# A change to a kernel

A Trainium2 kernel in Tile. Each change is traced through the code before it is run; then its result is given, and at the end why.

## The inputs

From the reference program:

~~~python
kernel_name = 'mk_adaln_d4_jaxref_r8_23a7aa'
~~~

The reference program's inputs, by name, type and shape:

~~~text
L0_attn_x: float32 [16, 256, 128]
L0_attn_wqkv: float32 [3072, 128]
L0_attn_wo: float32 [128, 1024]
L0_attn_q_norm_w: float32 [64]
L0_attn_k_norm_w: float32 [64]
L0_ffn_Wg: float32 [8, 128]
L0_ffn_W1: float32 [8, 256, 128]
L0_ffn_b1: float32 [8, 256]
L0_ffn_W2: float32 [8, 256, 128]
L0_ffn_b2: float32 [8, 256]
L0_ffn_W3: float32 [8, 128, 256]
L0_ffn_b3: float32 [8, 128]
L0_c: float32 [16, 128]
L0_wmod: float32 [128, 768]
L1_attn_emb_weight: float32 [32, 16]
L1_attn_qkv_w: float32 [3072, 128]
L1_attn_o_w: float32 [128, 1024]
L1_ffn_Wq: float32 [128, 128]
L1_ffn_bq: float32 [128]
L1_ffn_Wk: float32 [128, 128]
L1_ffn_bk: float32 [128]
L1_ffn_Wv: float32 [128, 128]
L1_ffn_bv: float32 [128]
L1_ffn_Wo: float32 [128, 128]
L1_ffn_bo: float32 [128]
L1_ffn_gW: float32 [128, 8]
L1_ffn_gb: float32 [8]
L1_ffn_W1: float32 [8, 128, 256]
L1_ffn_b1: float32 [8, 256]
L1_ffn_W2: float32 [8, 256, 128]
L1_ffn_b2: float32 [8, 128]
L1_ffn_ln1_g: float32 [128]
L1_ffn_ln1_b: float32 [128]
L1_ffn_ln2_g: float32 [128]
L1_ffn_ln2_b: float32 [128]
L1_c: float32 [16, 128]
L1_wmod: float32 [128, 768]
L2_attn_qw: float16 [128, 128]
L2_attn_kw: float16 [128, 128]
L2_attn_vw: float16 [128, 128]
L2_attn_ow: float16 [128, 128]
L2_ffn_gate_w: float32 [16, 128]
L2_ffn_gate_b: float32 [16]
L2_ffn_We1: float32 [16, 128, 64]
L2_ffn_be1: float32 [16, 64]
L2_ffn_We2: float32 [16, 64, 128]
L2_ffn_be2: float32 [16, 128]
L2_ffn_We3: float32 [16, 128, 64]
L2_ffn_be3: float32 [16, 64]
L2_ffn_ws1: float32 [128, 128]
L2_ffn_bs1: float32 [128]
L2_ffn_ws2: float32 [128, 128]
L2_ffn_bs2: float32 [128]
L2_ffn_ws3: float32 [128, 128]
L2_ffn_bs3: float32 [128]
L2_c: float32 [16, 128]
L2_wmod: float32 [128, 768]
L3_attn_W_qkv: float32 [128, 384]
L3_attn_b_qkv: float32 [384]
L3_attn_W_out: float32 [128, 128]
L3_attn_b_out: float32 [128]
L3_ffn_W_r: float32 [128, 128]
L3_ffn_W_k: float32 [128, 128]
L3_ffn_W_v: float32 [128, 128]
L3_ffn_mu_r: float32 [128]
L3_ffn_mu_k: float32 [128]
L3_c: float32 [16, 128]
L3_wmod: float32 [128, 768]
~~~

## The kernel

This version passes the check below. Parts that the changes do not touch are left out, as marked.

~~~python
from contextlib import ExitStack, nullcontext
import numpy as np
import concourse.bass as bass
import concourse.tile as tile
from concourse import mybir
from concourse._compat import with_exitstack
F32 = mybir.dt.float32
F16 = mybir.dt.float16
I32 = mybir.dt.int32
BF16 = mybir.dt.bfloat16
F32R = mybir.dt.float32r
AF = mybir.ActivationFunctionType
# ... lines 13 to 17 left out
B, T = 16, 256
NT = B * T
BLK = 512
NBLK = NT // BLK
# ... lines 22 to 25 left out
NPIECE = (2 * HALF + 8 * (PIECE - 1)) // PIECE
# ... lines 27 to 36 left out
        at = sum(p.shape[1] for p in parts)
# ... lines 38 to 153 left out
        self.kernel, self.engine = kernel, engine
# ... lines 155 to 162 left out
class _Kernel:
    def __init__(self, ctx, tc, t, out):
        self.ctx, self.tc, self.nc, self.t, self.out = ctx, tc, tc.nc, t, out
# ... lines 166 to 171 stand in the diff
        self.holds, self.tick, self.scattered = {}, 0, -1
        self.lists_on = False
        self.dve, self.act, self.gps = (_InOrder(self, e) for e in (tc.nc.vector, tc.nc.scalar, tc.nc.gpsimd))
    def pool(self, name, bufs, space=None, ctx=None):
        kw = {} if space is None else {"space": space}
# ... lines 177 to 183 left out
    def evac(self, out, in_):
        self.turn += 1
        if self.turn % 2:
# ... lines 187 to 193 left out
    def ordered(self, ins):
        if self.strict:
# ... lines 196 to 202 left out
    def load(self, name, pool, tag=None, dtype=F32, queue=None):
        src = self.t[name]
        s = pool.tile(list(src.shape), dtype, tag=tag or name, name="w_" + name)
# ... lines 206 to 240 left out
    def modulations(self, pool):
# ... lines 242 to 259 left out
        ab = pool.tile([P, 8, B], F32, tag="mod_ab", name="mod_ab")
# ... lines 261 to 266 stand in the diff
            pass
# ... lines 268 to 273 stand in the diff
        self.dve.tensor_sub(xc, src, ps)
        sq = self.ln.tile([P, BLK], F32, tag="ln_sq", name="ln_sq")[:, :n]
# ... lines 276 to 281 stand in the diff
        self.act.activation(sq, sq, AF.Exp, scale=-0.5)
        yield
        (self.dve if self.lists_on else self.gps).tensor_mul(xc, xc, sq)
        out.append(xc)
        yield
        yield
    def modulated(self, blk, l, half, dst):
        for _ in self.modulated_steps(blk, l, half, dst):
            pass
    def modulated_steps(self, blk, l, half, dst):
        out = []
        yield from self.normed_steps(self.x[:, blk * BLK : (blk + 1) * BLK], out)
        n = out[0]
        m = self.mods[l]
        for i in range(2):
            b = 2 * blk + i
            d = dst(b)
            src = n[:, i * T : (i + 1) * T]
            if len(d.shape) == 3:
                src = src.rearrange("p (g s) -> p g s", s=d.shape[2])
            self.dve.tensor_scalar(
                d, src, m[:, 3 * half + 1, b : b + 1], m[:, 3 * half, b : b + 1], ALU.mult, ALU.add
            )
    def add_scaled(self, b, ps, gate):
# ... lines 306 to 312 stand in the diff
            b, g, qc = u // 8, u % 8 // 2, u % 2
            d = D[b]
            nk = (qc + 1) * P if causal else T
            S = self.big().rearrange("p (h k) -> p h k", k=T)[:, :, :nk]
            if causal:
                for j in range(2):
                    o = S[:, 2 * j : 2 * j + 2, nk - P :]
                    self.mm(o, self.ident16, bc(self.below16.unsqueeze(1), [P, 2, P]), skip_group_check=True)
            for ci in range(2):
                for j in range(2):
                    r = slice(64 * j, 64 * j + 64)
                    self.mm(
                        S[:, 2 * j + ci],
                        d["qT"][r, 2 * g + ci, qc * P : (qc + 1) * P],
                        d["kT"][r, 2 * g + ci, :nk],
                        start=not causal and ci == 0,
                        skip_group_check=True,
                    )
            e = self.att.tile([P, 4, T], F32, tag="E", name="E", bufs=3)[:, :, :nk]
            return u, e, maxima(g, qc, S, e)
        def exps(u, e, found):
            tot = self.sm.tile([P, 4], F32, tag="sm_tot", name="sm_tot", bufs=4)
            Z, neg, scale = found
            for i in range(4):
                self.act.activation(e[:, i], Z[:, i], AF.Exp, bias=neg[:, i : i + 1], scale=scale, accum_out=tot[:, i : i + 1])
            E[u] = e, tot
        def weights(u):
            e, tot = E[u]
            inv = self.sm.tile([P, 4], F32, tag="sm_inv", name="sm_inv", bufs=4)
            self.dve.reciprocal(inv, tot)
            (self.dve if mid and u >= units - 15 else self.gps).tensor_mul(e, e, bc(inv.unsqueeze(2), list(e.shape)))
        def turn(u):
            b, qc = u // 8, u % 2
            d = D[b]
            e, _ = E.pop(u)
# ... lines 348 to 353 stand in the diff
                for i in range(4):
                    self.turned(ps[:, i * P : (i + 1) * P], e[:, i, kc * P : (kc + 1) * P])
                self.copy(not causal or qc == 0, d["PT"][kc][:, :, qc * P - first : (qc + 1) * P - first], ps.rearrange("p (h q) -> p h q", q=P))
        def products(b, g, PT):
            d = D[b]
            if g == 0:
                d["attT"] = self.att.tile([P, 8, T], F32, tag="attT", name="attT", bufs=1)
            ps = self.bank()
            for ci in range(2):
                for kc in range(2):
                    q0 = kc * P if causal else 0
                    for j in range(2):
                        h = 2 * (2 * g + ci) + j
                        o = ps[64 * j : 64 * j + 64, ci * T : (ci + 1) * T]
                        self.mm(o[:, q0:], d["v"][kc][:, 64 * h : 64 * h + 64], PT[kc][:, 2 * j + ci, :], start=kc == 0, stop=kc == 1)
            self.copy(g % 2 == 0, d["attT"][:, 2 * g : 2 * g + 2, :], ps.rearrange("p (c q) -> p c q", q=T))
            if g == 3:
                held.append(lambda: project(b))
        def project(b):
            ps = self.bank()
            attT = D.pop(b)["attT"]
# ... lines 375 to 380 stand in the diff
        for s in range(-lead, units + self.AHEAD + 1):
            before(s)
            now, held = held, []
            early(s)
            u = s - self.AHEAD
            if 0 <= u < units:
                turn(u)
                if u % 2:
                    held.append(lambda b=u // 8, g=u % 8 // 2, PT=D[u // 8]["PT"]: products(b, g, PT))
            behind(s)
            if not mid and 0 <= s - 1 < units:
                weights(s - 1)
            found = scores(s) if 0 <= s < units else None
            if not mid and found:
                exps(*found)
            if mid and 0 <= s - 1 < units:
                weights(s - 1)
            for f in now:
                f()
            if mid:
                mid(s)
            if mid and found:
                exps(*found)
            after(s)
        while held:
            now, held = held, []
            for f in now:
                f()
        self.strict = self.strict_all = False
    def copy(self, vector, out, in_):
        (self.dve.tensor_copy if vector else self.act.copy)(out, in_)
    def layer0_attn(self):
# ... lines 413 to 415 left out
        wo = self.load("a0_o", self.w, tag="wo")
# ... lines 417 to 423 left out
        with ExitStack() as ctx:
            self.ps_one = self.pool("ps_three", 3, PSUM, ctx=ctx)
            first = ExitStack()
# ... lines 427 to 449 left out
            hbs, D, others, turns = {}, {}, [], {}
            def norm(blk):
                hb = hbs[blk] = two.tile([P, BLK], F32, tag="hb", name="hb")
# ... lines 453 to 455 left out
            def rotate(r):
                b, s, a, n = r // 8, r % 8 // 4, r % 4 // 2, r % 2
                if r % 8 == 0:
                    D[b] = {k: two.tile([P, 8, T], F32, tag=k, name=k) for k in ("qT", "kT")}
                    D[b]["v"] = [two.tile([P, 1024], F32, tag=f"v{i}", name=f"v{i}") for i in range(2)]
                dst = D[b]["kT" if a else "qT"][:, 4 * n : 4 * n + 4, s * P : (s + 1) * P]
# ... lines 462 to 466 left out
            def early(s):
                turn_on(s + 9)
                turn_on(s + 12)
            def behind(s):
                turn_on(s + 12)
            def mid(s):
# ... lines 473 to 478 left out
                    self.list_zeros(self.w.tile([P, 4 * BLK], F32, tag="m3", name="zeros")[:, :BLK])
# ... lines 480 to 487 left out
            def after(s):
                turn_on(s + 11)
                b, i = divmod(s + 5, 8)
                if s % 2 and 0 <= b < B:
                    n, t = divmod(i // 2, 2)
                    self.values(tokens(b, t), n, wqkv, D[b]["v"][t])
                if s % 16 == 9 and s // 16 + 2 < NBLK:
                    others.append(norm(s // 16 + 2))
                if s == 8:
                    self.list_tables(self.l0)
                if s % 16 == 4 and s >= 20:
                    self.later.append(self.lists0(s // 16 - 1))
                self.advance()
                for g in others:
                    next(g, None)
            def maxima(g, qc, S, e):
# ... lines 504 to 573 left out
        at = pool.tile([P, n], F32, tag="t_at", name="t_at")
# ... lines 575 to 596 left out
    def list_tables(self, pool):
        self.in_pieces, self.listed_halves, self.tailed = False, 0, 0
        self.tails_begun = self.halves_done = self.summed = 0
        room = self.w.tile([P, 4 * BLK], F32, tag="m2", name="list_room")
        self.list_rows = self.w.tile([P, 4, BLK], F32, tag="m1", name="list_rows")
        at = 0
        def take(n):
            nonlocal at
            at += n
            return room[:, at - n : at]
# ... lines 607 to 615 left out
        self.list_z, self.behind = eight(), take(NPIECE * 8).rearrange("p (k e) -> p k e", e=8)
        self.comb1 = take(NTILE * 8).rearrange("p (t e) -> p t e", e=8)
        for h in range(2):
            self.hots.append(eight())
            self.two_w.append(two())
            self.place.append(two())
            self.origin.append(pool.tile([P, 2, 16], I32, tag=f"origin{h}", name=f"origin{h}"))
            self.piece.append(pool.tile([P, 2, NPIECE], I32, tag=f"piece{h}", name=f"piece{h}"))
            ends = pool.tile([P, 8], F32, tag=f"ends{h}", name=f"ends{h}")
            self.dve.tensor_copy(ends, self.first8)
            self.ends.append(ends)
        self.room_left = room[:, at:]
    def listed(self, blks, src, chosen, pool):
        half, t0 = divmod(4 * blks[0], 16)
# ... lines 630 to 635 stand in the diff
        for t in range(n):
            self.mm(
# ... lines 638 to 641 left out
                yield True
        at = pool.tile([P, n, 8], F32, tag="l_at", name="l_at")
        self.dve.scalar_tensor_tensor(at, pv[:, :n], float(P), bc(ends.unsqueeze(1), [P, n, 8]), ALU.mult, ALU.add)
        self.dve.scalar_tensor_tensor(ends, pv[:, n], float(P), ends, ALU.mult, ALU.add)
        yield
        z = self.list_z[:, :, :n]
        for i in range(2):
            self.dve.tensor_mul(z[:, i], H[:, i], at)
        yield
        place = self.place[half][:, :, ts]
        self.dve.tensor_reduce(place, z, AX.X, ALU.add)
# ... lines 653 to 658 stand in the diff
            if not self.strict_all:
                yield True
# ... lines 661 to 663 left out
            for t in range(4):
                for i in range(2):
                    while self.scattered == self.tick:
# ... lines 667 to 670 left out
        if blks[-1] % 4 == 3:
            yield from self.pieces(half, pool)
    def pieces(self, half, pool):
# ... lines 674 to 678 left out
        yield from self.pause()
# ... lines 680 to 683 left out
        behind = self.behind
        uptos = bc(upto.unsqueeze(1), [P, NPIECE, 8])
        self.dve.tensor_tensor(behind, bc(self.numbers.unsqueeze(2), [P, NPIECE, 8]), uptos, ALU.is_ge)
        e = pool.tile([P, NPIECE], F32, tag="p_e", name="p_e")
        self.dve.tensor_reduce(e, behind, AX.X, ALU.add)
        yield from self.pause()
        self.dve.tensor_mul(behind, behind, uptos)
        at = pool.tile([P, NPIECE], F32, tag="p_at", name="p_at")
        self.dve.tensor_reduce(at, behind, AX.X, ALU.max)
# ... lines 693 to 697 left out
        yield from self.pause()
        self.dve.scalar_tensor_tensor(tab[:, 0], e, float(HALF), at, ALU.mult, ALU.add)
        self.dve.tensor_scalar(tab[:, 1], e, float(P), None, ALU.mult)
        self.dve.tensor_copy(self.piece[half], tab)
        yield
        self.dve.tensor_sub(n, upto, n)
        self.dve.scalar_tensor_tensor(n, n, float(PIECE), self.first8, ALU.mult, ALU.subtract)
        z = self.list_z
        for i in range(2):
            self.dve.tensor_mul(z[:, i], self.hots[half][:, i], bc(n.unsqueeze(1), [P, 16, 8]))
        yield from self.pause()
        o = pool.tile([P, 2, 16], F32, tag="p_o", name="p_o")
        self.dve.tensor_reduce(o, z, AX.X, ALU.add)
        self.dve.tensor_add(o, o, self.place[half])
        self.dve.tensor_copy(self.origin[half], o)
        self.listed_halves += 1
    def piece_value(self, half, k, n, most):
        return self.nc.values_load(
            self.piece[half][0:1, k, n : n + 1], engines=[mybir.EngineType.SP], min_val=0, max_val=most,
            skip_runtime_bounds_check_because="an expert is at most 7, and its piece lies within its list's room",
# ... lines 718 to 738 left out
    def experts(self, n, begin, hidden, out, tail, sides):
        N, todo, tails = NBLK * n, [], list(sides)
        self.strict = True
        for i in range(N + 2):
            if i < N:
                blk, c = divmod(i, n)
                if c == 0:
                    begin(blk)
                todo.append((blk, c, hidden(blk, c)))
# ... lines 748 to 757 left out
        self.strict = False
# ... lines 759 to 763 left out
    def layer0_ffn(self):
        nc = self.nc
        b3 = self.load("f0_b3", self.w)
        N = 6 * P + 4
        room = self.w.tile([P, 4 * BLK], F32, tag="m3", name="f0_room")
# ... lines 769 to 811 left out
    def lists0(self, blk):
# ... lines 813 to 825 left out
        half, t0 = divmod(4 * blks[0], 16)
# ... lines 827 to 846 left out
        yield from self.listed(blks, lambda k: self.h0_of[k], c, pool)
    def layer1_attn(self):
# ... lines 849 to 851 left out
        wo = self.load("a1_o", self.w, tag="wo")
        with ExitStack() as ctx:
# ... lines 854 to 860 left out
            def norm(blk):
                while self.tailed <= blk:
                    self.advance()
                hb = hbs[blk] = two.tile([P, BLK], F32, tag="hb", name="hb")
                yield from self.modulated_steps(blk, 1, 0, lambda b: hb[:, (b % 2) * T : (b % 2 + 1) * T])
            def prepare(b, d):
                d["qT"] = two.tile([P, 8, T], F32, tag="qT", name="qT")
                d["kT"] = two.tile([P, 8, T], F32, tag="kT", name="kT")
                d["v"] = [two.tile([P, 1024], F32, tag=f"v{s}", name=f"v{s}") for s in range(2)]
# ... lines 870 to 882 stand in the diff
                neg = self.sm.tile([P, 4], F32, tag="sm_neg", name="sm_neg", bufs=4)
# ... lines 884 to 889 left out
            D, ready, norms = {}, {}, {}
            def run(g):
                for _ in g:
                    pass
            def before(s):
                b, i = divmod(s, 8)
                if i == 0 and b < B:
                    run(ready.pop(b))
                    if b % 2 == 0 and b + 2 < B:
                        norms[b // 2 + 1] = norm(b // 2 + 1)
                    if b + 1 < B:
                        if b % 2 == 1:
                            run(norms.pop((b + 1) // 2))
                        D[b + 1] = {}
                        ready[b + 1] = prepare(b + 1, D[b + 1])
            def after(s):
                if s == 8 * B - 24:
                    self.later.append(inner())
                self.advance()
                for g in list(norms.values()) + list(ready.values()):
                    next(g, None)
            self.wi = self.load("i1_w", self.w, tag="small")
            self.parts8_dram = self.pool("parts8", 3, DRAM)
            def inner():
                hb = self.h1
                for _ in self.modulated_steps(0, 1, 1, lambda b: hb[:, (b % 2) * T : (b % 2 + 1) * T]):
                    yield True
                parts = self.w.tile([P, 2, 2, BLK], F32R, tag="m3", name="first_parts")
                for _ in self.projected8(self.wi, hb, parts):
                    yield True
# ... lines 920 to 926 stand in the diff
        nc = self.nc
# ... lines 928 to 940 left out
    def relative_bias(self, bias):
        for h in range(NH):
            row = self.rel[h : h + 1, 0, P - 1 : P]
            src = bass.AP(tensor=row.tensor, offset=row.offset, ap=[[510, P], [1, 384]])
            self.nc.sync.dma_start(out=bias[h // 4][:, h % 4, :], in_=src)
    LEAD = 3
    def spaces8(self, pool, nt, ctx):
# ... lines 948 to 952 left out
        for n in range(2):
# ... lines 954 to 957 left out
            self.v8.append(v)
            m = pool.tile([P, nt, 2, 8], F32, tag=f"m8_{n}", name=f"m8_{n}")
            r = pool.tile([P, nt, 2, 16], F32R, tag=f"r8_{n}", name=f"r8_{n}")
            self.m8.append((m, r))
        self.q8 = []
        for n in range(3):
# ... lines 964 to 967 left out
            self.q8.append(q)
# ... lines 969 to 974 left out
    def parts8_steps(self, out, src, bias=None):
        nc = self.nc
        hi = out[:, 0]
        if bias is None:
            self.act.copy(hi, src)
            yield
            self.gps.tensor_sub(out[:, 1], src, hi.bitcast(F32))
        else:
            self.act.activation(hi, src, AF.Identity, bias=bias)
# ... lines 984 to 989 stand in the diff
            yield
# ... lines 991 to 996 left out
    def spread8(self, u):
# ... lines 998 to 1000 left out
        src = parts.rearrange("(c r) x t -> r c x t", r=16)
        for s in range(4):
            for a, of in enumerate((s // 2, 2 + s % 2)):
                if u == 0 and a:
                    self.nc.scalar.dma_start(out=out.bitcast(F32)[s::8, a], in_=src[:, :, of, tok])
                else:
                    self.moved(out.bitcast(F32)[s::8, a], src[:, :, of, tok])
        d["q"], d["k"] = out[:, 0], out[:, 1]
    def unit8(self, parts, hb, at, tok, wv, bias):
        self.units8.append(dict(parts=(parts, tok), hb=hb[:, tok], wv=wv, dst=at[:, tok], bias=bias, whole=(hb, at)))
    def attend8(self, group, prepare, finish, scale, causal=False, qmask=None):
# ... lines 1012 to 1014 left out
        first = then = [(c, t) for c in range(4) for t in ((1, 0) if causal else (0, 1))]
        per = len(first)
        units = group * NBLK
        U = self.units8 = []
        sides = []
        ready = {}
        held, behind = [], []
        self.fine = True
        def step(g):
            try:
                next(g)
                return True
# ... lines 1027 to 1034 stand in the diff
                run(ready.pop(blk))
                if blk + 1 < NBLK:
# ... lines 1037 to 1055 left out
        def values(u):
            d = U[u]
            pv = self.bank()
            for t in range(nt):
                self.mm(pv[:, t * P : (t + 1) * P], d["hb"][:, t * P : (t + 1) * P], d["wv"])
            for t in range(nt):
                self.act.copy(self.v8[u % 2][:, t, :, :8], pv[:, t * P : (t + 1) * P].rearrange("p (h d) -> p h d", d=8))
        def weighted(u, C, E):
            d = U[u]
            out = self.bank()[:, :NQ]
            for t in range(nt):
                q0 = t * P if causal else 0
# ... lines 1068 to 1079 left out
            if C == 3:
                sides.append(leave(u))
        def leave(u):
            d = U[u]
            a = self.att.tile([P, nt, NH, 8], F32, tag="a8", name="a8", bufs=1)
            for t in range(nt):
                ps = self.bank()
                for ci in range(4):
                    self.turned(ps[:, ci * P : (ci + 1) * P], d["oT"][:, ci, t * P : (t + 1) * P])
                o = ps.rearrange("p (h d) -> p h d", d=32)
# ... lines 1090 to 1096 stand in the diff
            if d["bias"] is None:
                self.act.copy(d["dst"], back[:, :NQ])
            else:
                self.act.activation(d["dst"], back[:, :NQ], AF.Identity, bias=d["bias"])
            yield
            if u % group == group - 1:
                yield from finish(u // group, *d["whole"])
        self.strict = self.pinned = True
        lead = per + self.LEAD
        cycle = -lead
        ready[0] = prepare(0)
        for cycle in range(-lead, units * per):
            mx, ex = cycle + lead, cycle
            mu, mt = divmod(mx, per)
            eu, et = divmod(ex, per)
            live_m, live_e = mu < units, ex >= 0
# ... lines 1113 to 1115 left out
            if live_e and et == 0 and eu + 2 < units:
                spread(eu + 2)
            if live_m:
                c, t = first[mt]
                nk = (t + 1) * P if causal else NQ
# ... lines 1121 to 1126 left out
                if qmask is not None:
                    for r in range(2):
                        self.mm(Sm[:, r, :, nk - P : nk], self.ident16, bc(qmask.unsqueeze(1), [P, 2, P]), skip_group_check=True)
                for n in range(2):
                    for r in range(2):
                        rows = slice(64 * r, 64 * r + 60)
                        q, k = d["q"][rows, 2 * c + n, t * P : (t + 1) * P], d["k"][rows, 2 * c + n, :nk]
                        self.mm(Sm[:, r, n, :nk], q, k, start=qmask is None and n == 0, skip_group_check=True)
            if live_e:
                xc, xt = then[et]
                q0 = xt * P if causal else 0
# ... lines 1138 to 1147 left out
            if live_e:
                E = e["E", xt] = self.att.tile([P, 2, 2, NQ], F32, tag="E8", name="E8", bufs=4)
                self.act.activation(E[:, :, :, q0:], Se[:, :, :, q0:], AF.Exp, scale=scale)
                if causal:
                    D = E[:, :, :, q0 : q0 + P].rearrange("p r n q -> p (r n) q")
                    self.gps.affine_select(D, D, [[0, 4], [1, P]], ALU.is_ge, 0.0, base=0, channel_multiplier=-1)
            if live_m and mt == per - 1:
                halved_maxima(mu)
            now, held = held, []
            for f in now:
                f()
            if live_m and mt == per - 1:
# ... lines 1160 to 1174 stand in the diff
            run(g)
        self.fine = self.pinned = False
        self.settle()
        self.strict = False
    def layer1_ffn(self):
# ... lines 1180 to 1183 left out
        m = self.mods[1]
# ... lines 1185 to 1195 left out
        with ExitStack() as ctx:
            one = self.pool("f1_one", 1, ctx=ctx)
# ... lines 1198 to 1203 stand in the diff
                yield
# ... lines 1205 to 1209 left out
                half, t0 = divmod(4 * blks[0], 16)
# ... lines 1211 to 1214 left out
                yield from self.top1_steps([], c, n, 8, one, "t1", drop=True, m=w[:, 0, ts], hot=H[:, 0, ts])
                yield
                yield from self.top1_steps([], c, n, 8, one, "t2", m=w[:, 1, ts], hot=H[:, 1, ts])
# ... lines 1218 to 1222 left out
                yield from self.listed(blks, lambda blk: xf[:, blk * BLK : (blk + 1) * BLK], c, one)
            with ExitStack() as c2:
# ... lines 1225 to 1227 left out
                self.spaces8(solo, 2, c2)
                def prepare(blk):
# ... lines 1230 to 1235 stand in the diff
                    else:
                        hb, parts = self.h1, self.first_parts
                    at = two.tile([P, BLK], F32, tag="at", name="at", bufs=3)
# ... lines 1239 to 1244 stand in the diff
                    self.dve.scalar_tensor_tensor(r, ps, self.v("i1_bo"), hb, ALU.add, ALU.add)
                    yield
                    out = []
                    yield from self.normed_steps(r, out)
# ... lines 1249 to 1251 left out
                    self.later.append(gates(blk))
                self.attend8(2, prepare, finish, 8**-0.5)
            sums = self.w.tile([P, 4, BLK], F32, tag="m3", name="list_sums")
            got = sums[:, 2:, :].rearrange("p a (b j d) -> p (a b) j d", j=2, d=P)
# ... lines 1256 to 1261 stand in the diff
                self.dve.tensor_add(acc, xb, y)
                yield
                found = []
                for _ in self.normed_steps(acc, found):
# ... lines 1266 to 1273 left out
                self.tailed += 1
# ... lines 1275 to 1287 left out
            self.later.append(self.first2(two))
            self.sparse("f1_W", [W[:, i] for i in range(5)], [got[:, i] for i in range(4)], hidden, 2 * P, two, ps_in, tail)
    def sparse(self, name, W, got, hidden, second, two, ps_in, tail):
        nc = self.nc
        U = [{} for _ in range(2 * NPIECE)]
        def fetch(n):
            d, (half, k) = U[n], divmod(n, NPIECE)
# ... lines 1295 to 1304 left out
        def turn(n):
            d = U[n]
            ps = ps_in.tile([P, BLK], F32, tag="in", name="ps_in")
            for j in range(2):
                self.turned(ps[:, j * P : (j + 1) * P], d["r"][:, j])
            d["x"] = two.tile([P, 2 * P], F32, tag="l_x", name="l_x")
            nc.vector.tensor_copy(d["x"], ps[:, : 2 * P])
# ... lines 1312 to 1325 left out
        self.strict = self.in_pieces = True
        N = 2 * NPIECE
        for n in range(-2, N + 2):
            if n + 2 < N:
                fetch(n + 2)
            if 0 <= n < N:
                turn(n)
# ... lines 1333 to 1336 left out
            if n == NPIECE + 1:
                self.halves_done = 1
                self.later.append(tail(0))
            for _ in range(3):
                self.advance()
# ... lines 1342 to 1344 left out
        if self.tails_begun == 4:
            self.later.append(tail(4))
        self.strict = False
    def list_sums(self, blk, comb, b2, wT, acc, tail):
        half, t0 = divmod(4 * blk, 16)
        while self.summed < blk - 1:
# ... lines 1351 to 1361 left out
        if blk + 1 < 4 * self.halves_done:
# ... lines 1363 to 1373 stand in the diff
        for i in range(2):
            for t in range(4):
# ... lines 1376 to 1379 left out
                if t == 1:
                    yield from self.pause()
# ... lines 1382 to 1385 left out
        self.summed = blk + 1
    def advance(self, held=False):
        left = []
        self.tick += 1
        for g in self.later:
            try:
                if not held or self.holds.get(g):
                    self.holds[g] = next(g)
                left.append(g)
            except StopIteration:
                self.holds.pop(g, None)
        self.later = left
    def settle(self):
        while any(self.holds.get(g) for g in self.later):
            self.advance(True)
    def first2(self, pool):
        while self.tailed < 1:
# ... lines 1403 to 1406 left out
        room = self.w.tile([P, 6 * P + BLK], F32, tag="wo", name="a2_w32")
        w, hb = self.w2, self.hb2 = room[:, : 6 * P], room[:, 6 * P :]
        self.dve.tensor_copy(w, w16)
        yield True
        for _ in self.modulated_steps(0, 2, 0, lambda b: hb[:, (b % 2) * T : (b % 2 + 1) * T]):
            yield True
        parts = pool.tile([P, 2, 2, BLK], F32R, tag="parts", name="parts")
        for _ in self.turned8(w, hb, parts, pool):
            yield True
        self.first_parts = self.stored8(parts)
    def layer2_attn(self):
# ... lines 1418 to 1420 left out
        with ExitStack() as ctx:
            two = self.pool("a2_two", 2, ctx=ctx)
            one = self.pool("a2_one", 1, ctx=ctx)
            self.ln = self.att = two
# ... lines 1425 to 1435 stand in the diff
                else:
                    hb, parts = self.hb2, self.first_parts
                at = two.tile([P, BLK], F32, tag="at", name="at", bufs=3)
# ... lines 1439 to 1444 stand in the diff
                    b = 2 * blk + i
                    self.add_scaled(b, ps[:, i * T : (i + 1) * T], self.mods[2][:, 2, b : b + 1])
                self.later.append(self.gates2(blk))
# ... lines 1448 to 1450 left out
    def turned8(self, w, hb, parts, pool):
        nc = self.nc
# ... lines 1453 to 1458 stand in the diff
                z, o = (x.rearrange("p (b t) -> p b t", t=T) for x in (ps, t))
                self.dve.tensor_mul(o, z, bc(self.c("sin2" if s else "cos2").unsqueeze(1), [P, 2, T]))
                turned.append(t)
# ... lines 1462 to 1464 left out
            yield from self.parts8_steps(parts[:, a], turned[0])
# ... lines 1466 to 1477 left out
    def gates2(self, blk):
        one = self.f2_one
        h = self.h2[:, blk * BLK : (blk + 1) * BLK]
# ... lines 1481 to 1486 stand in the diff
        yield from self.gate_softmax(g, 4, 16, one)
# ... lines 1488 to 1499 left out
        yield from self.top1_steps(found, gq, 4 * n, 4, one, "q1", drop=True)
        yield
        m1 = found[-1][0]
        m2 = one.tile([P, 4 * n], F32, tag="q2_m", name="q2_m")
# ... lines 1504 to 1507 left out
        yield from self.top1_steps(found, gs, n, 4, one, "k1", drop=True)
        yield
        k1 = found[-1][1]
        yield from self.top1_steps(found, gs, n, 4, one, "k2")
# ... lines 1512 to 1520 left out
        yield from self.top1_steps(found, g, n, 16, one, "t1", drop=True)
        h1 = found[-1][1]
        yield
        yield from self.top1_steps(found, g, n, 16, one, "t2")
        h2 = found[-1][1]
        yield
        self.dve.tensor_add(h1, h1, h2)
# ... lines 1528 to 1533 stand in the diff
            for i, tag in enumerate(("g_sc", "g_cp")):
# ... lines 1535 to 1544 left out
    def layer2_ffn(self):
# ... lines 1546 to 1551 left out
        with ExitStack() as ctx:
# ... lines 1553 to 1586 left out
            def hidden(blk, k):
# ... lines 1588 to 1592 left out
                hb = h[:, blk * BLK : (blk + 1) * BLK]
# ... lines 1594 to 1644 left out
        self.act.activation(dst, src, AF.Identity, bias=m[:, 3 * half, b : b + 1], scale=m[:, 3 * half + 1, b : b + 1])
# ... lines 1646 to 1650 left out
        xc = self.ln.tile([P, BLK], F32, tag="ln_xc", name="ln_xc")[:, :n]
# ... lines 1652 to 1670 left out
        for n, (dst, k) in enumerate(((self.k3, "a3_bk"), (self.v3, "a3_bv"))):
# ... lines 1672 to 1717 left out
    def layer3(self):
        self.tables()
        m = self.mods[3]
        with ExitStack() as ctx:
# ... lines 1722 to 1727 left out
            sides = []
# ... lines 1729 to 1740 left out
            def scores(u, c):
                d = U[u]
                k0, k1 = parts(u)[c]
                n = k1 - k0
                p = d["p", c] = two.tile([P, 8, T], F32, tag="qk", name="qk")
                self.dve.scalar_tensor_tensor(
                    p[:, :n], bc(d["q"].unsqueeze(1), [P, n, T]), self.v("a3_bq"), self.k3[:, k0:k1, :], ALU.add, ALU.mult
                )
# ... lines 1749 to 1763 left out
            def exps(u):
                d, n = U[u], u + 1
                S = d.pop("S")[:, :n, :]
                top = self.sm.tile([P, C], F32, tag="top3", name="top3")
                self.dve.tensor_reduce(top, S.rearrange("p k c -> p c k"), AX.X, ALU.max)
                e = d["E"] = two.tile([P, B, C], F32, tag="E3", name="E3")
                self.dve.tensor_sub(e[:, :n], S, bc(top.unsqueeze(1), [P, n, C]))
                self.act.activation(e[:, :n], e[:, :n], AF.Exp, scale=8**-0.5)
            def weights(u):
                e, n = U[u]["E"], u + 1
                tot = self.sm.tile([P, C], F32, tag="tot3", name="tot3")
                self.dve.tensor_reduce(tot, e[:, :n].rearrange("p k c -> p c k"), AX.X, ALU.add)
                self.dve.reciprocal(tot, tot)
                self.gps.tensor_mul(e[:, :n], e[:, :n], bc(tot.unsqueeze(1), [P, n, C]))
# ... lines 1778 to 1884 left out
    for step in STEPS:
# ... lines 1886 to 1901 left out
~~~

## The check

Each version is built for the chip and then run in the instruction-level simulator with its race detector on. The run must end, and the outputs must be finite and agree with the reference within bounds. A version can fail by a data race, a semaphore race, a deadlock, NaN or inf, wrong values, a read of memory that it has not written, or a refusal by the build. The simulator fills memory that was never written with NaN and refuses most reads of bytes that still belong to an earlier tile. Tile gives a tile its slot at its first write; tiles of one tag take their slots in the order in which the code first writes them, while other ready work may be reordered; a deadlock over slots is found when the kernel is built.

## Change 1, to the kernel above

~~~diff
--- before.py
+++ after.py
@@ -166,6 +166,7 @@
         self.turn = 0
         self.fine = self.pinned = False
         self.last_moved = None
+        self.left = None
         self.strict = self.strict_all = False
         self.later = []
         self.h0_of = {}
@@ -261,6 +262,16 @@
         nc.vector.tensor_mul(ab, ga, sg)
         nc.vector.scalar_tensor_tensor(ga, ab, 0.25, sg, ALU.max, ALU.mult)
         self.mods = [m[:, l] for l in range(4)]
+    BESIDE = 1.6
+    def room(self, us):
+        while self.left is not None and self.left < us / 2:
+            yield
+        if self.left is not None:
+            self.left -= us
+    def unbounded(self, f):
+        left, self.left = self.left, None
+        f()
+        self.left = left
     def normed(self, src):
         out = []
         for _ in self.normed_steps(src, out):
@@ -268,6 +279,7 @@
         return out[0]
     def normed_steps(self, src, out):
         n = src.shape[-1]
+        yield from self.room(0.9)
         ps = self.bank()[:, :n]
         self.mm(ps, self.c("mean"), src)
         xc = self.ln.tile([P, BLK], F32, tag="ln_xc", name="ln_xc")[:, :n]
@@ -276,6 +288,7 @@
         self.act.activation(sq, xc, AF.Square)
         yield
         yield
+        yield from self.room(0.9)
         ps = self.bank()[:, :n]
         self.mm(ps, self.c("mean"), sq)
         self.act.activation(sq, ps, AF.Ln, bias=self.eps5)
@@ -306,7 +319,7 @@
         xb = self.x[:, b * T : (b + 1) * T]
         self.dve.scalar_tensor_tensor(xb, ps, gate, xb, ALU.mult, ALU.add)
     AHEAD = 2
-    def attend64(self, D, wo, gates, causal, maxima, after, before=None, early=None, behind=None, mid=None, lead=0):
+    def attend64(self, D, wo, gates, causal, maxima, after, before=None, early=None, behind=None, mid=None, lead=0, pairs=False):
         units = B * 8
         held, E = [], {}
         def scores(u):
@@ -348,6 +361,7 @@
             if qc == 0:
                 first = [0, P if causal else 0]
                 d["PT"] = [self.att.tile([P, 4, T - f], F32, tag=f"PT{kc}", name=f"PT{kc}") for kc, f in enumerate(first)]
+                d.setdefault("PTs", []).append(d["PT"])
             for kc in range(qc + 1 if causal else 2):
                 first = kc * P if causal else 0
                 ps = self.bank()
@@ -375,6 +389,35 @@
             for ch in range(8):
                 self.mm(ps[:, :T], wo[:, ch * P : (ch + 1) * P], attT[:, ch, :], start=ch == 0, stop=ch == 7)
             self.add_scaled(b, ps[:, :T], gates[:, b : b + 1])
+        if pairs:
+            self.strict = True
+            for p in range(units // 2 + 2):
+                s = 2 * p
+                before(s)
+                if 0 <= s - 2 < units:
+                    weights(s - 2)
+                after(s)
+                now, held = held, []
+                for f in now:
+                    f()
+                if 0 <= s - 1 < units:
+                    weights(s - 1)
+                after(s + 1)
+                for u in (s - 3, s - 2):
+                    if 0 <= u < units:
+                        turn(u)
+                for u in (s, s + 1):
+                    if u < units:
+                        exps(*scores(u))
+                u = s - 3
+                if 0 <= u < units:
+                    products(u // 8, u % 8 // 2, D[u // 8]["PTs"].pop(0))
+            while held:
+                now, held = held, []
+                for f in now:
+                    f()
+            self.strict = False
+            return
         none = lambda s: None
         before, early, behind = before or none, early or none, behind or none
         self.strict, self.strict_all = True, mid is not None
@@ -630,6 +673,7 @@
         n = 4 * len(blks)
         ts = slice(t0, t0 + n)
         H, ends = self.hots[half][:, :, ts], self.ends[half]
+        yield from self.room(0.13 * (n + 1))
         ps = self.bank()
         pv = ps[:, : 8 * (n + 1)].rearrange("p (t e) -> p t e", e=8)
         self.mm(pv[:, :n], self.prefix, chosen, start=True, stop=False, skip_group_check=True)
@@ -653,6 +697,7 @@
         idx = pool.tile([P, 2, n], I32, tag="l_i", name="l_i", bufs=2)
         self.dve.tensor_copy(idx, place)
         for k, blk in enumerate(blks):
+            yield from self.room(0.5)
             ps = self.bank()
             for t in range(4):
                 self.turned(ps[:, t * P : (t + 1) * P], src(blk)[:, t * P : (t + 1) * P])
@@ -870,13 +915,14 @@
                 h = hbs[b // 2][:, b % 2 * T : (b % 2 + 1) * T]
                 for c0 in range(0, 8, 2):
                     for a, dst, scale in ((0, d["qT"], -0.125), (1, d["kT"], 1.0)):
+                        n = c0 + a
                         ps = self.bank()
                         for ch in range(2):
                             o = a * 1024 + (c0 + ch) * P
                             self.mm(ps[:, ch * T : (ch + 1) * T], wqkv[:, o : o + P], h)
                         nc.scalar.activation(dst[:, c0 : c0 + 2, :], ps.rearrange("p (c q) -> p c q", q=T), AF.Copy, scale=scale)
-                        if a == 1:
-                            s, n = divmod(c0 // 2, 2)
+                        if n >= 4:
+                            s, n = divmod(n - 4, 2)
                             self.values(h[:, s * P : (s + 1) * P], n, wqkv, d["v"][s])
                         yield
             def maxima(g, qc, S, e):
@@ -920,7 +966,7 @@
                 self.first_parts = self.stored8(parts)
             D[0] = {}
             ready[0] = prepare(0, D[0])
-            self.attend64(D, wo, self.mods[1][:, 2, :], False, maxima, after, before=before)
+            self.attend64(D, wo, self.mods[1][:, 2, :], False, maxima, after, before=before, pairs=True)
             self.settle()
         self.f0.close()
     def relative_values(self, pool):
@@ -984,6 +1030,7 @@
             self.dve.scalar_tensor_tensor(out[:, 1], src, bias, hi.bitcast(F32), ALU.add, ALU.subtract)
     def projected8(self, w, hb, parts):
         for a, bias in enumerate(("i1_bq", "i1_bk")):
+            yield from self.room(0.9)
             ps = self.bank()
             self.mm(ps, w[:, a * P : (a + 1) * P], hb)
             yield from self.parts8_steps(parts[:, a], ps, self.v(bias))
@@ -1027,8 +1074,10 @@
             except StopIteration:
                 return False
         def run(g):
-            while step(g):
-                pass
+            def all_of_it():
+                while step(g):
+                    pass
+            self.unbounded(all_of_it)
         def spread(u):
             blk, i = divmod(u, group)
             if i == 0:
@@ -1090,7 +1139,11 @@
                 inv = self.sm.tile([P, NH, 1], F32, tag="inv8", name="inv8")
                 self.dve.reciprocal(inv, o[:, :, 8:9])
                 self.dve.tensor_mul(a[:, t], o[:, :, :8], bc(inv, [P, NH, 8]))
-                yield
+            if self.left is not None:
+                self.left -= 1.1
+            yield
+            yield
+            yield from self.room(0.3)
             back = self.bank()
             for t in range(nt):
                 self.turned(back[:, t * P : (t + 1) * P], a[:, t].rearrange("p h d -> p (h d)"))
@@ -1160,15 +1213,17 @@
                 held.append(lambda u=mu: less_maxima(u))
             if live_e and et == 0:
                 held.append(lambda u=eu: values(u))
+            self.left = 0.0 if behind else self.BESIDE - 0.5 * len(now)
+            sides = [g for g in sides if step(g)]
             for g in ready.values():
                 step(g)
-            sides = [g for g in sides if step(g)]
             self.advance()
             now, behind = behind, []
             for f in now:
                 f()
             if live_e and et % nt == nt - 1:
                 behind.append(lambda u=eu, C=xc, E=[e.pop(("E", t)) for t in range(nt)]: weighted(u, C, E))
+        self.left = None
         for f in held + behind:
             f()
         for g in sides:
@@ -1198,6 +1253,8 @@
             gb = one.tile([P, 8], F32, tag="gb", name="gb")
             nc.gpsimd.dma_start(out=gb, in_=self.t["f1_gb"].to_broadcast([P, 8]))
             def gates(blk):
+                yield
+                yield from self.room(0.6)
                 self.block_logits(xf[:, blk * BLK : (blk + 1) * BLK], wg, 8, comb[:, 4 * blk : 4 * blk + 4, :], gb)
                 yield
                 yield from self.gate_softmax(comb[:, 4 * blk : 4 * blk + 4, :], 4, 8, one)
@@ -1230,6 +1287,7 @@
                     if blk:
                         hb = two.tile([P, BLK], F32, tag="hb", name="hb", bufs=3)
                         yield from self.modulated_steps(blk, 1, 1, lambda b: hb[:, (b % 2) * T : (b % 2 + 1) * T])
+                        yield
                         parts = self.w.tile([P, 2, 2, BLK], F32R, tag="m3", name="parts")
                         yield from self.projected8(wi, hb, parts)
                         parts = self.stored8(parts)
@@ -1239,6 +1297,7 @@
                     for i in range(2):
                         self.unit8(parts, hb, at, slice(i * T, (i + 1) * T), wi[:, 2 * P : 3 * P], self.v("i1_bv"))
                 def finish(blk, hb, at):
+                    yield from self.room(0.9)
                     ps = self.bank()
                     self.mm(ps, wi[:, 3 * P :], at)
                     r = two.tile([P, BLK], F32, tag="r", name="r")
@@ -1256,6 +1315,7 @@
             def tail(blk):
                 acc = sums[:, blk % 2, :]
                 yield from self.list_sums(blk, comb, b2, self.h1[:8, :], acc, tail)
+                yield from self.room(0.5)
                 y = self.sums_turned(acc)
                 yield True
                 xb = xf[:, blk * BLK : (blk + 1) * BLK]
@@ -1363,11 +1423,13 @@
             self.later.append(tail(blk + 1))
         for _ in range(9 if self.in_pieces else 2):
             yield
+        yield from self.room(0.5)
         ps = self.bank()
         for t in range(4):
             self.turned(ps[:8, t * P : (t + 1) * P], comb[:, 4 * blk + t, :])
         self.act.copy(wT, ps[:8, :])
         yield
+        yield from self.room(1.0)
         ps = self.bank()
         for t in range(4):
             self.mm(ps[:, t * P : (t + 1) * P], wT[:, t * P : (t + 1) * P], b2, skip_group_check=True)
@@ -1425,11 +1487,14 @@
             self.spaces8(one, 2, ctx)
             below = self.half_copy(one, "below")
             def prepare(blk):
-                while self.tailed <= blk:
-                    self.advance()
+                def tails():
+                    while self.tailed <= blk:
+                        self.advance()
+                self.unbounded(tails)
                 if blk:
                     hb = two.tile([P, BLK], F32, tag="hb", name="hb", bufs=3)
                     yield from self.modulated_steps(blk, 2, 0, lambda b: hb[:, (b % 2) * T : (b % 2 + 1) * T])
+                    yield
                     parts = self.w.tile([P, 2, 2, BLK], F32R, tag="wqkv", name="parts")
                     yield from self.turned8(w, hb, parts, two)
                     parts = self.stored8(parts)
@@ -1439,6 +1504,7 @@
                 for i in range(2):
                     self.unit8(parts, hb, at, slice(i * T, (i + 1) * T), w[:, 4 * P : 5 * P], None)
             def finish(blk, hb, at):
+                yield from self.room(0.9)
                 ps = self.bank()
                 self.mm(ps, w[:, 5 * P :], at)
                 for i in range(2):
@@ -1453,6 +1519,7 @@
         for a in range(2):
             turned = []
             for s in range(2):
+                yield from self.room(0.9)
                 ps = self.bank()
                 self.mm(ps, w[:, (2 * a + s) * P : (2 * a + s + 1) * P], hb)
                 t = pool.tile([P, BLK], F32, tag=f"rot{s}", name=f"rot{s}", bufs=2 - s)
@@ -1481,6 +1548,7 @@
         yield
         yield from self.modulated_steps(blk, 2, 1, lambda b: h[:, b % 2 * T : (b % 2 + 1) * T])
         yield
+        yield from self.room(0.6)
         g = self.comb2[:, 4 * blk : 4 * blk + 4, :]
         self.block_logits(h, self.wg2, 16, g)
         yield
@@ -1528,6 +1596,7 @@
         self.dve.tensor_mul(orig, h1, orig)
         for b in range(blk - 3, blk + 1):
             yield
+            yield from self.room(0.5)
             ps = self.bank()
             for i in range(4):
                 self.turned(ps[:16, i * P : (i + 1) * P], self.comb2[:, 4 * b + i, :])
~~~

### Trace

1. The hunks, in order.
 - `self.left`, `BESIDE`, `room`, `unbounded`: Python build-time state only; no memory.
 - `normed_steps`: `room(0.9)` before each of its two `self.bank()` calls (tags `ln_xc`, `ln_sq`).
 - `attend64`: a `pairs` argument, a list `d["PTs"]`, and a second loop taking two units a trip (tags `E`, `PT0/PT1`, `attT`, `sm_*`).
 - `listed`: `room` before the two bank takes.
 - layer 1 `prepare`: the `values` calls move to loop steps 4 to 7 (tags `v0`, `v1`); layer 1 passes `pairs=True`.
 - `projected8`, `turned8`, `finish` twice, `gates`, `tail`, `list_sums`, `gates2`: `room` before a bank.
 - `run` and the wait on `self.tailed`: wrapped in `unbounded`.
 - `leave`: both turns in one step, two yields, `room(0.3)`.
 - `attend8` loop: sets `left`, steps `sides` before `ready`, sets None at the end. One more `yield` in each `prepare` given to `attend8`.

2. E slots in the pair loop: does `bufs=3` suffice? In a middle trip s=10, E holds 7, 8, 9. `weights(8)` and `weights(9)` come first, then `turn(7)` and `turn(8)` pop and read their tiles. Then `scores(10)` and `scores(11)` with `exps` write two. Live afterwards: 9, 10, 11. Three tiles, and both releases precede the new writes in code order. On the first trip only 0 and 1 are written. At s=128, `turn(125)` and `turn(126)` run; at s=130, `turn(127)`. `range(66)` reaches s=130, so no unit is missed.

3. Does the pair loop read the right PT? At s=4, `turn(1)` fills the q half 1 of PT from unit 0; `turn(2)` has qc=0, so it makes a new `d["PT"]` and appends it. `products(0, 0, D[0]["PTs"].pop(0))` takes the first one. At s=10, `turn(7)` uses D[0], `turn(8)` uses D[1], and `products` pops D[0]'s last. Two PT generations are live. The old loop also ran `turn(u)` of the next pair before the held `products`, so its schedule already needed two slots; the pool line is left out, but that need is unchanged.

4. attT with `bufs=1`: `products(0, 3)` at s=10 appends `project(0)`; at s=12 the `for f in now` runs it before `products(1, 0)` of unit 9 writes a new attT. Release precedes the write. For b=15, `products` runs at s=130 and `while held` runs `project(15)`. `D.pop(b)` comes after the last use of that D.

5. v slots: does `prepare(b+1)` write v while b-1 still needs it? The last read of v of b-1 is `products(b-1, 3)` for unit 8b-1, at trip s=8b+2, after both `after` calls. `prepare(b+1)` gets steps 0 and 1 at s=8b, 2 and 3 at s=8b+2, and 4 at s=8b+4. With `n = c0 + a`, values start at n=4, so the first v write follows that `products`. `divmod(n - 4, 2)` yields (0,0), (0,1), (1,0), (1,1): all four parts are written. `run(ready.pop(b))` finishes any rest before `scores(8b)`. qT and kT of b-1 were last read by `scores(8b-1)` at trip 8b-2, before step 0. `after(104)` is still called since both s and s+1 are passed, so `inner` starts.

6. Engines and waits in the pair loop: `strict` is set and cleared, `strict_all` stays false. No new operand kind appears; GpSimd still multiplies E in SBUF only, and the Trainium skill says it cannot access PSUM. `sm_tot` with four slots covers three live units.

7. Can `room` spin forever in the build? It yields while `left < us / 2`, and `left` is refilled only each `attend8` cycle. The printed drains: `spread` calls `run`, which puts `left` at None; `prepare`'s wait in layer 2 is inside `unbounded`; the ending drains follow `self.left = None`; `settle` follows it as well. In `layer1_attn` left is None, so `room` yields nothing. `normed` and `modulated` drain by `pass`, but no printed call to them lies inside an `attend8` cycle.

8. Does every wait get served? `behind` is filled on odd et, so even cycles get 0.0 and odd ones 1.6 less 0.5 per held call. With LEAD 3, lead is 11; et=1 has `values` (1.1), et=5 has `less_maxima` (1.1), et=3 and 7 have 1.6. The largest demand possible in `listed`, n=8, is 1.17, needing 0.585: met at 1.6. `room(1.0)` needs 0.5. All are reachable.

9. `leave` with `a8` `bufs=1`: leave(13) is added at cycle 112, writes `a` at 113, yields at 114, and at 115 has 1.6, so `back` reads `a`. leave(14) writes at 121. The release precedes. The new `sides` rebinding comes before `weighted` appends, so nothing is dropped.

10. Does a `gates2` straddle the closing of `a2_two`, where `self.ln` lives? `finish(6)` waits at 116 (0.0), passes at 117 and appends `gates2(6)`. Its first bank waits at 118, passes at 119. The second reaches `room` at 121, where 1.1 less leave(14)'s 1.1 gives 0; it waits at 122 and passes at 123 (1.3 left). The multiply comes at 124, the modulation at 126. The loop ends at 127, so the `ln` tiles are finished. `gates2(7)` has taken no `ln` tile by the printed code: `settle` moves only holders.

11. Does throttling let too many `ln_xc` tiles be live in layer 2? `prepare`, a `tail` and `gates2` may each be inside `normed_steps`, and a `room` wait stretches the middle by a few cycles; the pool has two slots. The old code admitted the same three users. Yields inside `tail` and the ordering of `_InOrder` are left out, so no cycle is shown. Possible trouble, not established.

12. Order among `later` generators: `advance` walks oldest first, so the older takes the budget first; `gates` and `gates2` of one kind begin with the same sequence 16 cycles apart. Nothing printed lets a younger one overtake.

13. Forecast: arithmetic is unchanged and each traced reuse follows its last read. The riskiest new access is v of block b+1, closed by `if n >= 4`, which puts its first write after `products` of unit 8b-1. The residual risk is a slot deadlock from the stretched steps in layer 2. A pass is expected.

Verdict before the run: it passes the check (chance of passing: 72 in 100).

### Result

The version deadlocked.

~~~text
DeadlockException: Deadlock detected!
Tile w_f2_W3_26079 (needed by I-26080, InstDMACopy from kernel.py::207) is waiting for a slot of tag 'm2' of pool 'weights' (bufs=1); all of that tag's slots are held by list_room_16198.
Tile w_f2_W1_26077 (needed by I-26078, InstDMACopy from kernel.py::207) is waiting for a slot of tag 'm1' of pool 'weights' (bufs=1); all of that tag's slots are held by list_rows_16199.
Tile w_f2_W2_26081 (needed by I-26082, InstDMACopy from kernel.py::207) is waiting for a slot of tag 'm3' of pool 'weights' (bufs=1); all of that tag's slots are held by list_sums_20019.
Tile ln_xc_23579 (needed by I-23580, InstTensorTensor from kernel.py::158) is waiting for a slot of tag 'ln_xc' (without tag= or offset=, a tile's tag is its name) of pool 'a2_two' (bufs=2); all of that tag's slots are held by ln_xc_23271, ln_xc_23527.
If the tiles on a line above must be live at the same time, raise bufs= for their tag or give some of them another tag.
  line 1967, in kernel: with _tile.TileContext(nc) as tc:
~~~

## Trying a fix

Step 11 left this open. `ln_xc_23579` finds both slots of `ln_xc` in `a2_two` held by `ln_xc_23271` and `ln_xc_23527`; the lines for `w_f2_W1`, `W2` and `W3` likely wait behind it. `normed_steps` writes `xc`, and its caller reads it five yields later. The change's second `room(0.9)` lengthens that span, and the other waits shift the phases of three users: `prepare`, `gates2` and `tail`, of which two can overlap. Under `pinned`, a third `tensor_sub` precedes the reads that free a slot. A repair must bound the live tiles at two, also in drains. Extra slots cost unknown space, and dropping one wait bounds nothing. A held `tail` keeps `acc`, shared with the tail two blocks later, so that one must wait for `tailed`.

~~~diff
--- before.py
+++ after.py
@@ -168,4 +168,5 @@
         self.last_moved = None
         self.left = None
+        self.norming = self.entered = 0
         self.strict = self.strict_all = False
         self.later = []
@@ -269,4 +270,6 @@
         if self.left is not None:
             self.left -= us
+    def crowded(self):
+        return self.norming + self.entered - self.tailed > 1
     def unbounded(self, f):
         left, self.left = self.left, None
@@ -304,4 +307,5 @@
     def modulated_steps(self, blk, l, half, dst):
         out = []
+        self.norming += 1
         yield from self.normed_steps(self.x[:, blk * BLK : (blk + 1) * BLK], out)
         n = out[0]
@@ -316,4 +320,5 @@
                 d, src, m[:, 3 * half + 1, b : b + 1], m[:, 3 * half, b : b + 1], ALU.mult, ALU.add
             )
+        self.norming -= 1
     def add_scaled(self, b, ps, gate):
         xb = self.x[:, b * T : (b + 1) * T]
@@ -1315,4 +1320,6 @@
             def tail(blk):
                 acc = sums[:, blk % 2, :]
+                while self.tailed < blk - 1:
+                    yield
                 yield from self.list_sums(blk, comb, b2, self.h1[:8, :], acc, tail)
                 yield from self.room(0.5)
@@ -1322,4 +1329,7 @@
                 self.dve.tensor_add(acc, xb, y)
                 yield
+                while self.crowded():
+                    yield
+                self.entered += 1
                 found = []
                 for _ in self.normed_steps(acc, found):
@@ -1494,4 +1504,9 @@
                 if blk:
                     hb = two.tile([P, BLK], F32, tag="hb", name="hb", bufs=3)
+                    while self.crowded():
+                        if self.left is None:
+                            self.advance()
+                        else:
+                            yield
                     yield from self.modulated_steps(blk, 2, 0, lambda b: hb[:, (b % 2) * T : (b % 2 + 1) * T])
                     yield
@@ -1547,4 +1562,6 @@
         h = self.h2[:, blk * BLK : (blk + 1) * BLK]
         yield
+        while self.crowded():
+            yield
         yield from self.modulated_steps(blk, 2, 1, lambda b: h[:, b % 2 * T : (b % 2 + 1) * T])
         yield
~~~

Each of the three users in layer 2 now enters only with at most one other tile live, and `prepare` advances the holders when it is drained, so a third `ln_xc` cannot be written early. No space is added. The count relies on `self.tailed` rising after the left-out last use of `found`. Later tails start later, and a delayed `gates2` may meet the next one in `f2_one` or a closing pool; a second hidden deadlock is also possible. A pass is somewhat likelier than not. Chance of passing: 60 in 100.

The patched version passed the check.

The run bears out that holding entries to two live norms removes the deadlock; the patched version was not run on a chip. It cures the fault, giving up some overlap of `tail`, `prepare` and `gates2`. The wait on `tailed` was not tested alone, and the place of the left-out last use of `found` was guessed. The count also needs `self.tailed` to be 0 when the tails of layer 1 begin. `list_tables` sets it so, but its call for that layer is left out. "dropping one wait bounds nothing" is too strong: it would bound each hold, not their number. `prepare` and `finish` in layer 1 and `first2` still enter ungated, and `finish`, which calls `normed_steps` directly, is not counted either.

## Why change 1 failed

A tile's first write waits for a free slot of its tag. The names `_InOrder` and `pinned` say that the vector engine's work here is also kept in code order, though most lines of `_InOrder` are left out. The `tensor_sub` of a third norm then stays ahead of the reads that would free a slot, so no more norms may be open at once, in code order, than `bufs` allows. Before the change, `modulated_steps` went from the write of `xc` to its last read in five yields; the last use in `tail` is left out. That fixed spacing and the cycles at which the norms began kept them within two slots, since no printed line counted open norms.

On a chip. The build stops while the instructions are being ordered, so no program exists and nothing reaches a chip.

On a chip. The build stops while the instructions are being ordered, so no program exists and nothing reaches a chip.

The trace in hindsight. Step 11 reached the right tag, pool and three users, then left it as "Possible trouble, not established" because "The old code admitted the same three users". It had the decisive difference in hand, that a `room` wait "stretches the middle", but did not weigh it: even cycles with work in `behind` set `left` to 0.0, and other generators can spend what later cycles supply.

Step 10 followed only the last cycles. There it could leave `tail` and `prepare` out: `spread(14)` drains the last `prepare` at cycle 96, and that `prepare` has first waited for `self.tailed`. It says nothing of the earlier cycles, in which `prepare`, a `tail` and `gates2` can share the budget. Step 12 compared like with like only; a `tail` and a `gates2` were not set side by side. Its last sentence is false: `room` tests each caller's own `us`, so a younger generator with a smaller `us` can pass while an older one waits. Step 7 tested for endless spinning, not for slots held during the wait.

Step 8's maximum for `room` is right as arithmetic, yet being reachable once says nothing about how long a slot is held.

To carry over. When a change adds a variable wait inside a generator between a tile's first write and its last read, and the instructions are kept in code order, count how many generators can stand in that span at once and compare with `bufs`; the old fixed spacing no longer bounds it.
